# A change to a kernel

A Trainium2 kernel in raw Bass for eight cores. Each change is traced through the code before it is run; then its result is given, and at the end why.

## The inputs

The reference program's inputs, by name, type and shape, before any split over the cores:

~~~text
x: float32 [8, 256, 128]
ctx_1024: float32 [8, 256, 128]
g_xattn: float32 [4]
g_ffn: float32 [4]
L0_xattn_igate_kernel: float32 [384, 4]
L0_xattn_igate_bias: float32 [4]
L0_xattn_fgate_kernel: float32 [384, 4]
L0_xattn_fgate_bias: float32 [4]
L0_xattn_rms_scale: float32 [32]
L0_ffn_router_w: float32 [128, 8]
L0_ffn_w1: float32 [8, 128, 512]
L0_ffn_b1: float32 [8, 512]
L0_ffn_w2: float32 [8, 512, 128]
L0_ffn_b2: float32 [8, 128]
L0_ffn_gamma: float32 [8, 128]
L0_ffn_beta: float32 [8, 128]
L1_xattn_Wq: float32 [128, 128]
L1_xattn_Wk: float32 [128, 128]
L1_xattn_Wv: float32 [128, 128]
L1_ffn_router_w: float32 [32, 128]
L1_ffn_router_bias: float32 [32]
L1_ffn_gate_w: float32 [32, 128, 128]
L1_ffn_up_w: float32 [32, 128, 128]
L1_ffn_down_w: float32 [32, 128, 128]
L1_ffn_sgate_w: float32 [512, 128]
L1_ffn_sup_w: float32 [512, 128]
L1_ffn_sdown_w: float32 [128, 512]
L2_xattn_Wq: float32 [128, 128]
L2_xattn_Wkv: float32 [16, 128]
L2_xattn_Wc: float32 [128, 128]
L2_ffn_q_w: float32 [128, 128]
L2_ffn_q_b: float32 [128]
L2_ffn_k_w: float32 [128, 64]
L2_ffn_k_b: float32 [64]
L2_ffn_v_w: float32 [128, 64]
L2_ffn_v_b: float32 [64]
L2_ffn_o_w: float32 [128, 128]
L2_ffn_o_b: float32 [128]
L2_ffn_router_w: float32 [128, 8]
L2_ffn_router_b: float32 [8]
L2_ffn_w1: float32 [8, 128, 256]
L2_ffn_b1: float32 [8, 256]
L2_ffn_w2: float32 [8, 256, 128]
L2_ffn_b2: float32 [8, 128]
L3_xattn_Wq: float32 [128, 128]
L3_xattn_bq: float32 [128]
L3_xattn_Wk: float32 [128, 128]
L3_xattn_bk: float32 [128]
L3_xattn_Wv: float32 [128, 128]
L3_xattn_bv: float32 [128]
L3_ffn_gate_w: float32 [8, 128]
L3_ffn_lb_bias: float32 [8]
L3_ffn_w1: float32 [8, 128, 128]
L3_ffn_w2: float32 [8, 128, 128]
L3_ffn_cfc: float32 [128, 128]
L3_ffn_cproj: float32 [128, 128]
~~~

## The kernel

This version passes the check below. Parts that the changes do not touch are left out, as marked.

~~~python
from contextlib import ExitStack
import numpy as np
import concourse.bass as bass
from concourse import mybir
F32 = mybir.dt.float32
F16 = mybir.dt.float16
BF16 = mybir.dt.bfloat16
U32 = mybir.dt.uint32
ALU = mybir.AluOpType
ACT = mybir.ActivationFunctionType
X_AXIS = mybir.AxisListType.X
CORES = 8
P = 128
N, D = 256, 128
T = N // P
NHEAD = 16
BLK = 32
HG = P // BLK
GROUPS = NHEAD // HG
NEG = -1e30
# ... lines 21 to 27 stand in the diff
WARM_OUT = (4, 1)
WARM_UP = 8
PIECE = 1024
RING = 4
class Steps:
    def __init__(self, sem):
        self.sem, self.n = sem, 0
    def inc(self, ins):
        ins.then_inc(self.sem, 1)
        self.n += 1
    def link(self, eng, ins):
        ins.then_inc(self.sem, 1)
        self.n += 1
        eng.wait_ge(self.sem, self.n)
class Ctx:
    pass
def ln_vector(nc, k, dve, i, prep=(), packs=()):
    st = k.dve_steps
    for t in range(T):
        ins = nc.vector.bn_stats(k.stats[:, t, :], k.x[:, t, :])
        st.inc(ins)
    dve.wait_ge(st.sem, st.n)
    for t in range(T):
        ins = nc.vector.bn_aggr(k.mv[:, t, :], k.stats[:, t, :])
# ... lines 52 to 65 left out
def warm_up(nc, k, products, bank=5):
    for _ in range(products):
        nc.tensor.matmul(k.ps[:, bank, :], k.shift_zeros[:, 0:P], k.shift_zeros[:, :], start=True, stop=True)
def ln_tensor(nc, k, pe, i, prep=(), after=None):
# ... lines 70 to 75 left out
    for t in range(T):
        pe.wait_ge(k.ln_xn, T * i + t + 1)
        nc.tensor.transpose(k.ps[:, 7, t * P:(t + 1) * P], k.xn[:, t, :], k.ident).then_inc(k.ln_tp, 1)
    if WARM_TURNED[i]:
        warm_up(nc, k, WARM_TURNED[i])
def ln_scalar(nc, k, act, i, prep=()):
# ... lines 82 to 85 left out
    act.wait_ge(k.ln_tp, T * (i + 1))
    nc.scalar.activation(k.xnT[:, :], k.ps[:, 7, 0:N], ACT.Copy).then_inc(k.ln_T, 1)
# ... lines 88 to 94 stand in the diff
        self.pieces = []
        for tag in ("l0f", "l1f", "l2f", "l3f"):
            cols = k.d[tag + "_up"].shape[1]
            for a in range(0, cols, PIECE):
                self.pieces.append((tag, a, min(PIECE, cols - a), k.up_at[tag] + a))
        self.first = {tag: [p[0] for p in self.pieces].index(tag) for tag in ("l0f", "l1f", "l2f", "l3f")}
    def whole(self, nc, sp, name, dst, src):
        sp.dma_start(dst[:, :], src).then_inc(self.s[name], 16)
    def piece(self, nc, sp, p):
        tag, a, n, _ = self.pieces[p]
        if p >= RING:
            sp.wait_ge(self.s_lo, p - RING + 1)
        sp.dma_start(self.k.ring[:, p % RING, 0:n], self.k.d[tag + "_up"][:, a:a + n]).then_inc(self.s_piece[p % RING], 16)
    def make_hi(self, nc, act, p, part=0, parts=1, scale=True):
        _, _, n, at = self.pieces[p]
# ... lines 110 to 113 left out
        ins = nc.scalar.activation(self.k.w_hi[:, at + a:at + b], piece, ACT.Copy, scale=W_SCALE)
# ... lines 115 to 118 left out
    def make_lo(self, nc, pool, p, part=0, parts=1):
        _, _, n, at = self.pieces[p]
# ... lines 121 to 123 left out
        ins = nc.gpsimd.tensor_tensor(self.k.w_lo[:, at + a:at + b], self.k.ring[:, p % RING, a:b], self.k.w_hi[:, at + a:at + b],
                                      ALU.subtract)
        if part == parts - 1:
            ins.then_inc(self.s_lo, 1)
    def scale_lo(self, nc, dve, p):
        _, _, n, at = self.pieces[p]
        dve.wait_ge(self.s_hi, p + 1)
        nc.vector.scalar_tensor_tensor(self.k.w_lo[:, at:at + n], self.k.ring[:, p % RING, 0:n], W_SCALE, self.k.w_hi[:, at:at + n],
                                       ALU.mult, ALU.subtract).then_inc(self.s_lo, 1)
    def need(self, pe, tag, col):
        pe.wait_ge(self.s_lo, self.first[tag] + col // PIECE + 1)
    def sync(self, nc, sp, attentions):
# ... lines 136 to 138 left out
        sp.dma_start(k.ctx[:, :, :], d["ctx"].rearrange("(t p) d -> p t d", p=P)).then_inc(self.s["ctx"], 16)
        self.whole(nc, sp, "first", k.first, d["first"])
        sp.wait_ge(k.s_eps, 1)
        sp.dma_start(k.first_rows[0:4, :], d["first_rows"]).then_inc(self.s["first_rows"], 16)
        for name, dst in (("consts", k.consts), ("l1x", k.w["l1x"])):
# ... lines 144 to 146 left out
        for name, dst in (("l0f_aux", k.aux["l0f"]), ("l0f_dn", k.dn["l0f"]), ("l2x", k.w["l2x"])):
            self.whole(nc, sp, name, dst, d[name])
        for p in (RING, RING + 1):
            self.piece(nc, sp, p)
# ... lines 151 to 157 stand in the diff
        sp.wait_ge(k.l0f_downs, 8)
        for name in ("l2f_dn", "l3f_dn"):
            self.whole(nc, sp, name, k.dn[name[:3]], d[name])
# ... lines 161 to 163 left out
        sp.wait_ge(attentions[2].done, 1)
        attentions[3].place_keys(nc, sp)
def mlstm(nc, k, prep):
    NH, HD = 4, 32
# ... lines 168 to 174 left out
    wide = k.P32[:, 0, :]
# ... lines 176 to 181 left out
    cols = k.small[:, 0:4 * NH].rearrange("p (i t r) -> p i t r", i=2, t=T)
# ... lines 183 to 189 left out
    L = k.loads
# ... lines 191 to 193 left out
    def tensor(pe):
# ... lines 195 to 226 left out
        def turn(i, src):
# ... lines 228 to 255 left out
    def scalar(act):
        st = k.act_steps
# ... lines 258 to 269 left out
        L.make_hi(nc, act, 0, scale=False)
        act.wait_ge(s_top, 1)
        nc.scalar.activation(em, m_, ACT.Exp, scale=-1.0).then_inc(s_em, 1)
        L.make_hi(nc, act, 1, scale=False)
# ... lines 274 to 282 left out
        L.make_hi(nc, act, 2, scale=False)
        act.wait_ge(s_n, 1)
        nc.scalar.activation(squares, out[:, :, :, 0:HD], ACT.Square).then_inc(s_sq, 1)
        L.make_hi(nc, act, 3, 0, 2, scale=False)
        act.wait_ge(s_ss, 1)
        nc.scalar.activation(ss, ss, ACT.Sqrt).then_inc(s_rs, 1)
        L.make_hi(nc, act, 3, 1, 2, scale=False)
        act.wait_ge(L.s["consts"], 16)
        for p in prep:
            p.scalar(act)
    def pool(pool):
        pool.wait_ge(L.s["ctx"], 16)
        nc.gpsimd.tensor_copy(Vm[:, :, :, 0:HD], k.ctx[:, :, :].rearrange("p t (h e) -> p t h e", h=NH)).then_inc(s_v, 1)
    def vector(dve):
        st = k.dve_steps
        dve.wait_ge(L.s["x"], 16)
        ln_vector(nc, k, dve, 0)
        dve.wait_ge(L.s["early"], 16)
# ... lines 301 to 306 stand in the diff
        nc.vector.tensor_scalar(rms, k.rms_w, 1.0, float(np.sqrt(HD)), ALU.add, ALU.mult)
        dve.wait_ge(s_g, 1)
        st.link(dve, nc.vector.tensor_scalar(f_min, k.ps[f_row, 6, 0:N], k.gate_b[f_row, 1:2], None, ALU.add))
        nc.vector.scalar_tensor_tensor(e1, f_min, -1.0, f_min, ALU.mult, ALU.min).then_inc(s_abs, 1)
# ... lines 311 to 314 left out
        nc.vector.scalar_tensor_tensor(a_, k.ps[i_row, 6, 0:N], k.gate_b[i_row, 0:1], cs, ALU.add, ALU.subtract).then_inc(s_a, 1)
        dve.wait_ge(s_a, 1)
        st.link(dve, nc.vector.tensor_tensor_scan(top, a_, a_, -3e38, ALU.max, ALU.max))
        nc.vector.tensor_tensor(m_, cs, top, ALU.add).then_inc(s_top, 1)
        dve.wait_ge(k.s_fill, 1)
        nc.vector.tensor_scalar(ntop, top, -1.0, None, ALU.mult).then_inc(s_ntop, 1)
# ... lines 321 to 326 left out
        for r in range(NH):
# ... lines 328 to 331 left out
            nc.vector.scalar_tensor_tensor(cT[r % 2], k.ps[:, r, 0:W3], SCALE, dT[r % 2], ALU.mult, ALU.mult).then_inc(s_c, 1)
# ... lines 333 to 335 left out
        at = k.attn[:, :, :].rearrange("p t (h e) -> p t h e", h=NH)
# ... lines 337 to 343 left out
        nc.vector.tensor_tensor(ss, ss, flat, ALU.add).then_inc(s_ss, 1)
        nc.vector.tensor_tensor(at, summed, rms.rearrange("p (h e) -> p h e", h=NH).unsqueeze(1).to_broadcast([P, T, NH, HD]), ALU.mult)
        dve.wait_ge(s_rs, 1)
        st.link(dve, nc.vector.reciprocal(ss, ss))
# ... lines 348 to 353 stand in the diff
    def __init__(self, nc, k, tag, ln, E, K, kind, router, bias=None, guard=None):
        self.nc, self.k, self.tag, self.ln, self.E, self.K, self.kind = nc, k, tag, ln, E, K, kind
        self.router, self.bias, self.guard = router, bias, guard
        self.s_xh, self.s_xl, self.s_logits, self.s_arg, self.s_exp, self.s_G = k.feed_sems
        self.at = ("l0f", "l1f", "l2f", "l3f").index(tag) + 1
        E, K = self.E, self.K
        cut = lambda at, n: k.misc[:, at:at + T * n].rearrange("p (t e) -> p t e", t=T)
        self.pick, self.left = cut(0, E + 8), cut(96, E + 8)
        self.raw, self.ex, self.mask, self.pm = [cut(192 + 64 * i, E) for i in range(4)]
# ... lines 363 to 370 left out
    def turned_scalar(self, act):
        nc, k = self.nc, self.k
        act.wait_ge(k.ln_tp, T * (self.ln + 1))
        nc.scalar.activation(k.xh[:, :], k.ps[:, 7, 0:N], ACT.Copy).then_inc(self.s_xh, 1)
# ... lines 375 to 395 left out
    def pick_vector(self, dve):
        nc, st, E, K = self.nc, self.k.dve_steps, self.E, self.K
# ... lines 398 to 420 left out
    def weigh_vector(self, dve, midway=None, scale=1.0):
        nc, k, st, E = self.nc, self.k, self.k.dve_steps, self.E
        one, ex, pm = self.one, self.ex, self.pm
        by_token = one.unsqueeze(2).to_broadcast([P, T, E])
        dve.wait_ge(self.s_exp, self.at)
        if self.kind == "softmax_top":
            st.link(dve, nc.vector.scalar_tensor_tensor(pm, ex, 1.0, self.mask, ALU.add, ALU.mult))
            nc.vector.tensor_scalar(k.G[:, :, 0:E], pm, 0.5 * scale, None, ALU.mult).then_inc(self.s_G, 1)
            dve.wait_ge(self.s_G, self.at)
            return
        if self.kind == "sigmoid":
            st.link(dve, nc.vector.tensor_scalar(ex, ex, 1.0, None, ALU.add))
            st.link(dve, nc.vector.reciprocal(ex, ex))
        if self.kind == "softmax_all":
            nc.vector.tensor_tensor(pm, ex, self.mask, ALU.mult)
            st.link(dve, nc.vector.tensor_reduce(one, ex, X_AXIS, ALU.add))
            st.link(dve, nc.vector.reciprocal(one, one))
            st.link(dve, nc.vector.tensor_tensor(pm, pm, by_token, ALU.mult))
        else:
            st.link(dve, nc.vector.tensor_tensor(pm, ex, self.mask, ALU.mult))
        if midway is not None:
            midway()
        st.link(dve, nc.vector.tensor_reduce(one, pm, X_AXIS, ALU.add))
        if self.guard is not None:
            st.link(dve, nc.vector.tensor_scalar(one, one, self.guard[1], None, self.guard[0]))
        st.link(dve, nc.vector.reciprocal(one, one))
        nc.vector.scalar_tensor_tensor(k.G[:, :, 0:E], pm, scale, by_token, ALU.mult, ALU.mult).then_inc(self.s_G, 1)
        dve.wait_ge(self.s_G, self.at)
    def up(self, pe, out, col):
        nc, k = self.nc, self.k
        at = k.up_at[self.tag] + col
# ... lines 452 to 454 left out
def normed_experts(nc, k, ln, prep=(), packs=()):
    tag, E, NF, R = "l0f", 8, 4, 2
    a, L = k.aux[tag], k.loads
    router, b1, gamma, b2, beta = a[:, 0:8], a[:, 8:40], a[:, 40:1064], a[:, 1064:2088], a[:, 2088:2216]
# ... lines 459 to 467 left out
    s_up, s_act, s_xb, s_R, s_var, s_rs, s_gtp, s_gT, s_beta = [k.sem(f"{tag}_{n}") for n in (
        "up", "hidden", "residual", "summed", "var", "rstd", "gates_tp", "gates_T", "beta")]
    s_dn, k.l0f_var = k.l0f_downs, s_var
    bank = lambda e, b: k.ps[:, b, 0:N]
    down = lambda e: k.ps[:, 4 + e % R, 0:N].rearrange("p (t d) -> p t d", t=T)
    def tensor(pe):
# ... lines 474 to 478 left out
        def downs(e):
            pe.wait_ge(s_act, NF * (e + 1))
            if e == 0:
                pe.wait_ge(L.s["l0f_dn"], 16)
            if e >= R:
                pe.wait_ge(s_R, e - R + 1)
            for t in range(T):
                for b in range(NF):
                    w2 = k.dn[tag][:, (e * NF + b) * P:(e * NF + b + 1) * P]
                    ins = nc.tensor.matmul(down(e)[:, t, :], H[e % R][:, b, t * P:(t + 1) * P], w2, start=(b == 0), stop=(b == NF - 1))
            ins.then_inc(s_dn, 1)
# ... lines 490 to 508 left out
    def scalar(act):
# ... lines 510 to 514 left out
        for e in range(E):
            if e >= R:
                act.wait_ge(s_dn, e - R + 1)
            for b in range(NF):
                i = e * NF + b
                act.wait_ge(s_up, i + 1)
                nc.scalar.activation(H[e % R][:, b, :], k.ps[:, b, 0:N], ACT.Gelu, bias=b1[:, i:i + 1],
                                     scale=1.0 / W_SCALE).then_inc(s_act, 1)
# ... lines 523 to 546 left out
    def vector(dve):
        st = k.dve_steps
# ... lines 549 to 581 left out
        for e in range(E + 1):
            if e < E:
                stats(e)
            if e == 4:
                dve.wait_ge(s_beta, 1)
                st.link(dve, nc.vector.tensor_tensor(acc, acc, k.ps[:, 7, 0:N].rearrange("p (t d) -> p t d", t=T), ALU.add))
            if e:
                weighted(e - 1)
# ... lines 590 to 675 stand in the diff
    def ups(self, pe, u):
        k, f = self.k, self.f
        banks = self.banks(u)
        k.loads.need(pe, self.tag, (max(b for _, bs in banks for b in bs) + 1) * P - 1)
        if u >= self.ring:
            if self.kind == "gelu":
                pe.wait_ge(self.s_act, 2 * (u - self.ring + 1))
            else:
                pe.wait_ge(self.s_raw, u - self.ring + 1)
        for bank, blocks in banks:
            for i, b in enumerate(blocks):
# ... lines 687 to 699 stand in the diff
        f.exp_scalar(act)
        per = len(self.banks(0))
        for s in self.steps():
            if s < U:
                bank, n = self.banks(s)[0][0], self.cols(s)
# ... lines 705 to 711 stand in the diff
                                             ACT.Gelu, bias=self.b1[:, b:b + 1], scale=1.0 / W_SCALE).then_inc(self.s_act, 1)
                else:
                    if s >= 2:
# ... lines 715 to 726 stand in the diff
            nc.scalar.preload_act_table_set("sqrt_and_others")
    def pool(self, pool):
        for _, p in self.make:
            self.k.loads.make_lo(self.nc, pool, p)
    def hidden(self, dve, u):
# ... lines 732 to 796 stand in the diff
        g.tensor(pe)
    def scalar(act):
# ... lines 799 to 812 left out
        ins = nc.scalar.activation(a.V[:, t, :, 0:a.dv], values_psum(k, a, bank, t), ACT.Copy)
    return ins
class ContextKeys:
    def __init__(self, nc, k, a, part, bank, place=None):
        self.nc, self.k, self.a, self.part, self.bank = nc, k, a, part, bank
# ... lines 818 to 833 left out
    def scalar(self, act):
        nc, k, a = self.nc, self.k, self.a
        act.wait_ge(self.s_p, self.place + 1)
        if self.groups:
# ... lines 838 to 841 left out
            for g, kk in self.groups:
                hi = k.hi[:, 4 + g % 2, :]
# ... lines 844 to 850 left out
    def vector(self, dve):
# ... lines 852 to 857 left out
        for g, kk in self.groups:
            hi = k.hi[:, 4 + g % 2, :]
# ... lines 860 to 866 left out
        self.nc, self.k, self.a, self.biased, self.banks = nc, k, a, biased, banks
# ... lines 868 to 883 left out
        for part in (0, 2):
# ... lines 885 to 896 left out
class Attention:
# ... lines 898 to 900 left out
    def __init__(self, nc, k, n, tag, ln, kd, dv, scale, w, K, V, in_sem, keys, bias=None, bias_v=None, done=None):
        self.done, self.after, self.split = done, None, None
        self.nc, self.k, self.n, self.tag, self.ln, self.kd, self.dv, self.scale = nc, k, n, tag, ln, kd, dv, scale
# ... lines 904 to 925 left out
        self.MT = [k.ps[:, b, N:N + P].bitcast(F16) for b in (6, 6, 7, 6)]
# ... lines 927 to 953 left out
        ins = nc.tensor.matmul(self.q_psum(g), self.w["q"][:, g * P:(g + 1) * P], k.xnT[:, :], start=True, stop=True)
# ... lines 955 to 979 left out
    def turn(self, pe, g):
        nc, k = self.nc, self.k
        pe.wait_ge(self.s_nm, self.b_nm + g + 1)
        if g:
            pe.wait_ge(self.s_qa, self.b_qa + g)
# ... lines 985 to 991 stand in the diff
        if hc == 0:
            pe.wait_ge(self.s_qa, self.b_qa + g + 1)
# ... lines 994 to 1008 left out
        at = 2 * (g % 2)
# ... lines 1010 to 1015 left out
    def turn_out(self, pe, g):
        nc, k = self.nc, self.k
        pe.wait_ge(self.s_ot, self.b_ot + g + 1)
        for t in range(T):
            ins = nc.tensor.transpose(k.ps[:, 2 + t, g * P:(g + 1) * P], self.OS[g][:, t * P:(t + 1) * P], k.ident)
        if g == GROUPS - 1:
            ins.then_inc(self.s_otp, 1)
# ... lines 1023 to 1029 stand in the diff
        if self.mqa:
            self.score_context(pe)
        for g in range(2 if self.keys == "ctx" else 3):
# ... lines 1033 to 1044 left out
        for u in range(self.UNITS):
# ... lines 1046 to 1063 left out
                self.max_scores(pe, g + 1, (3,) if g else (2, 3))
            if hc == 1 and g >= 1:
                self.weigh(pe, g - 1)
# ... lines 1067 to 1076 stand in the diff
        if self.bias is not None and g == 0:
            act.wait_ge(self.s_sb, 1)
# ... lines 1079 to 1144 left out
        nc, k, st = self.nc, self.k, self.k.dve_steps
# ... lines 1146 to 1160 left out
    def vector(self, dve):
        nc, k, st, dv = self.nc, self.k, self.k.dve_steps, self.dv
# ... lines 1163 to 1187 left out
        ins = nc.vector.tensor_tensor(self.attn, self.O[:, :, :, 0:dv], self.rs.unsqueeze(3).to_broadcast([P, T, NHEAD, dv]), ALU.mult)
        if self.done is not None:
            ins.then_inc(self.done, 1)
        else:
            st.link(dve, ins)
    def select_sems(self):
        k, tag = self.k, self.tag
        self.s_score, self.s_oh, self.s_ohtp, self.s_ohT, self.s_sel, self.s_chosen = [
            k.sem(f"{tag}_{x}") for x in ("context_scores", "onehot", "onehot_tp", "onehot_T", "selected", "chosen")]
        as_f16 = lambda u: k.P32[:, u, 0:N].bitcast(F16)
        self.oh = as_f16(0).rearrange("p (t m) -> p t m", t=T)
        self.ohT = as_f16(1).rearrange("p (m q) -> p m q", m=T)
        self.chosen_keys = k.ps[:, 1, 0:N]
        self.ohTp = k.ps[:, 6, 0:N].bitcast(F16)
# ... lines 1202 to 1205 left out
    def choose(self, pe):
        nc, k = self.nc, self.k
# ... lines 1208 to 1214 stand in the diff
            ins = nc.tensor.matmul(self.chosen_keys, k.Kc[:, m, :], self.ohT[:, m, :], start=(m == 0), stop=(m == T - 1))
        ins.then_inc(self.s_sel, 1)
# ... lines 1217 to 1223 left out
    def choice_scalar(self, act):
        nc, k = self.nc, self.k
        act.wait_ge(self.s_ohtp, 1)
        nc.scalar.activation(k.P32[:, 1, 0:N].bitcast(F16), self.ohTp, ACT.Copy).then_inc(self.s_ohT, 1)
# ... lines 1228 to 1231 left out
        nc.scalar.activation(self.V[:, :, 0, 0:8], k.ps[:, 0, 0:T * 8].rearrange("p (t e) -> p t e", t=T),
                             ACT.Copy).then_inc(self.s_chosen, 1)
    def choice_vector(self, dve):
        nc, k, st = self.nc, self.k, self.k.dve_steps
# ... lines 1236 to 1250 left out
def attention_stage(nc, k, a, add, prep=(), pieces=(), after=None):
# ... lines 1252 to 1269 left out
def projected_attention_stage(nc, k, a, add, w_out, later, prep=()):
# ... lines 1271 to 1349 left out
    out, at = {}, 0
# ... lines 1351 to 1354 left out
def program(nc, d, out):
    with ExitStack() as ctx:
        k = Ctx()
        k.d = d
        def sb(name, shape, dt=F32):
            return ctx.enter_context(nc.sbuf_tensor(name, shape, dt))
        k.sem = lambda name: ctx.enter_context(nc.semaphore(name))
        k.x, k.xn, k.ctx, k.attn = [sb(n, [P, T, D]) for n in ("x", "xn", "ctx", "attn")]
# ... lines 1363 to 1365 left out
        k.early = sb("early", [P, sum(EARLY.values())])
        k.consts, k.ones = sb("consts", [P, sum(CONSTS.values())]), sb("ones", [1, P])
        k.Qs, k.hi = sb("Qs", [P, GROUPS, N], F16), sb("hi", [P, GROUPS + 2, N], F16)
        k.first = k.hi[:, :, :].rearrange("p g n -> p (g n)").bitcast(F32)[:, 0:sum(FIRST.values())]
        k.first_rows = k.Qs[:, :, :].rearrange("p g n -> p (g n)").bitcast(F32)[:, 0:sum(FIRST_ROWS.values())]
        e = {**views(k.early, EARLY), **views(k.consts, CONSTS), **views(k.first, FIRST), **views(k.first_rows, FIRST_ROWS)}
# ... lines 1372 to 1379 stand in the diff
        k.aux = {"l0f": sb("l0f_aux", [P, L0F_AUX])}
        cols = {t: (d[t + "_up"].shape[1], d[t + "_dn"].shape[1]) for t in ("l0f", "l1f", "l2f", "l3f")}
        k.w_hi, k.w_lo = [sb(n, [P, cols["l0f"][0] + cols["l1f"][0]], F16) for n in ("w_hi", "w_lo")]
        downs = sb("w_down", [P, cols["l0f"][1] + cols["l1f"][1]])
        k.up_at, k.dn, at = {}, {}, [0, 0]
# ... lines 1385 to 1387 left out
        at = [0, 0]
# ... lines 1389 to 1391 left out
        k.ring = sb("ring", [P, RING, PIECE])
        k.KZ, context_keys = sb("KZ", [P, GROUPS, HG, N], F16), sb("K", [P, GROUPS, N], F16)
        k.Qaug, k.NM = sb("Qaug", [P, 2, N], F16), sb("NM", [P, 2, T, P], F16)
# ... lines 1395 to 1397 left out
        own_keys = k.PL[:, 2:3, :].rearrange("p a (g n) -> p (a g) n", g=GROUPS)
        k.shift_zeros = k.NM[:, :, :, :].rearrange("p r t n -> p (r t n)")
# ... lines 1400 to 1418 stand in the diff
        pairs = lambda a, b: [(e, e + 1) for e in range(a, b, 2)]
        l1, l2, l3 = [k.loads.first[t] for t in ("l1f", "l2f", "l3f")]
        att = [Attention(nc, k, 0, "l1x", 2, 8, 8, float(1 / np.sqrt(8.0)), w["l1x"], context_keys, V8, "l1x", "ctx"),
               Attention(nc, k, 1, "l2x", 4, 8, 8, float(1 / np.sqrt(8.0)), w["l2x"], None, V1, "l2x", "chosen", done=k.sem("l2x_attn")),
               Attention(nc, k, 2, "l2m", 5, 4, 4, 0.5, w["l2m"], own_keys, V4, "l2m", "own", bias=w["l2m"]["bias"],
                         bias_v=w["l2m"]["bias_v"], done=k.sem("l2m_attn")),
# ... lines 1425 to 1431 left out
        gated = [Gated(nc, k, "l1f", "swiglu", 3, pairs(0, 36), (0, 1), feed[0], ln=3,
                       make=list(zip((4, 6, 8, 10, 12, 13, 14, 15, 16), range(l1 + 4, len(k.loads.pieces))))),
                 Gated(nc, k, "l2f", "gelu", 5, [(e,) for e in range(8)], (), feed[1], b1=w["l2m"]["b1"],
                       b2=w["l2m"]["b2"][0:8, :], src=latent),
                 Gated(nc, k, "l3f", "relu2", 7, [(0,)] + pairs(1, 9), (0,), feed[2], ln=7, done=k.s_done)]
        early = [ContextKeys(nc, k, att[0], part, (1, 2, 0)[part], place) for place, part in enumerate((2, 0, 1))]
# ... lines 1438 to 1443 left out
        with nc.Block() as block:
            @block.sync
            def _(sp):
# ... lines 1447 to 1452 left out
            def _(pe):
# ... lines 1454 to 1456 left out
            def _(act):
# ... lines 1458 to 1460 left out
            def _(dve):
# ... lines 1462 to 1464 left out
            def _(pool):
                nc.gpsimd.memset(k.first_rows, 0.0)
                nc.gpsimd.memset(k.ln_eps[:, :], LN_EPS).then_inc(k.s_eps, 1)
# ... lines 1468 to 1474 stand in the diff
                    nc.gpsimd.memset(V[:, :, :, dv:dv + 1], 1.0)
                    nc.gpsimd.memset(V[:, :, :, dv + 1:BLK], 0.0)
                Vm = k.P32[:, 2, 0:T * 4 * 33].rearrange("p (t h e) -> p t h e", t=T, h=4)
                nc.gpsimd.memset(Vm[:, :, :, 32:33], 1.0).then_inc(k.s_fill, 1)
                pool.wait_ge(k.s_fill, 2)
                nc.gpsimd.memset(k.Kc[:, :, :].rearrange("p t (j r) -> p (t j) r", r=BLK)[:, :, 0:2], SHIFT)
                nc.gpsimd.memset(k.KZ[:, :, :, :].rearrange("p g j n -> p (g j n)").bitcast(F32), 0.0).then_inc(k.s_fill, 1)
                for stage in stages:
                    stage["gpsimd"](pool)
def joined(spec, parts):
    a = np.zeros((P, sum(spec.values())), np.float32)
    at = 0
    for name, width in spec.items():
        part = parts[name]
# ... lines 1489 to 1491 left out
def layouts(i):
# ... lines 1493 to 1496 left out
    def blocks(a, kd):
# ... lines 1498 to 1514 left out
    for n, (kd, lo) in enumerate(((8, 2), (8, 1), (4, 2), (4, 1))):
        signs[:, n] = np.where((row >= 2 + lo * kd) & (row < 2 + (lo + 1) * kd), -1.0, np.where((row < 2) & (lo == 1), 1.0, 0.0))
    o["early"] = joined(EARLY, dict(
        ident=np.eye(P), gates=np.repeat(np.stack([f(i["g_xattn"]), f(i["g_ffn"])], 1).reshape(1, 8), P, 0),
        gate_w=gate_w.reshape(P, -1), gate_b=gate_b))
    o["first"] = joined(FIRST, dict(
        rms=np.repeat(np.tile(f(i["L0_xattn_rms_scale"]), 4).reshape(1, D), P, 0),
        mask=np.concatenate([tri, np.zeros((P, P)), tri], 1)))
    o["consts"] = joined(CONSTS, dict(
# ... lines 1524 to 1533 stand in the diff
    four = lambda a: f(a).reshape(4, P, D)
    o["l0f_aux"] = np.concatenate([f(i["L0_ffn_router_w"]), hidden_cols(i["L0_ffn_b1"]), spread(i["L0_ffn_gamma"]),
                                   spread(i["L0_ffn_b2"]), joined(dict(beta=D), dict(beta=f(i["L0_ffn_beta"])))], 1)
    o["l0f_up"], o["l0f_dn"] = first(i["L0_ffn_w1"]), tile_rows(i["L0_ffn_w2"])
    gate, up = [np.concatenate([tr(four(i[f"L1_ffn_{s}"])), tr(i[f"L1_ffn_{e}"])], 1) for s, e in (("sgate_w", "gate_w"), ("sup_w", "up_w"))]
# ... lines 1539 to 1558 left out
def kernel(**inputs):
# ... lines 1560 to 1562 left out
    shared = {n: np.ascontiguousarray(a) for n, a in layouts(inputs).items()}
# ... lines 1564 to 1573 left out
~~~

## The check

Each version is built for the chip and then run in the instruction-level simulator with its race detector on. The run must end, and the outputs must be finite and agree with the reference within bounds. A version can fail by a data race, a semaphore race, a deadlock, NaN or inf, wrong values, a read of memory that it has not written, or a refusal by the build. The simulator fills memory that was never written with NaN and refuses most reads of bytes that still belong to an earlier tile.

## Change 1, to the kernel above

~~~diff
--- before.py
+++ after.py
@@ -21,7 +21,6 @@
 BIG = 3e38
 LN_EPS = 1e-5
 SHIFT = 1024.0
-G_SCALE = 1024.0
 W_SCALE = 64.0
 WARM = (0, 9, 10, 9, 8, 2, 9, 13)
 WARM_TURNED = (0, 3, 2, 3, 2, 2, 2, 3)
@@ -88,7 +87,7 @@
 class Loads:
     def __init__(self, nc, k):
         self.k = k
-        self.s = {n: k.sem("in_" + n) for n in ("x", "early", "ctx", "first", "first_rows", "consts", "l0f_aux", "l0f_dn", "l1x", "l1f_dn", "gating", "l2x",
+        self.s = {n: k.sem("in_" + n) for n in ("x", "early", "ctx", "first", "first_rows", "consts", "l0f_aux", "l0f_dn", "l1x", "l1f_dn", "l2x",
                                                 "l2m", "l3x", "l2f_dn", "l3f_dn")}
         self.s_piece = [k.sem(f"in_piece{i}") for i in range(RING)]
         self.s_hi, self.s_lo = k.sem("piece_hi"), k.sem("piece_lo")
@@ -151,7 +150,7 @@
         attentions[0].place_keys(nc, sp)
         for p in (RING + 2, RING + 3):
             self.piece(nc, sp, p)
-        for name, dst in (("gating", k.gating), ("l2m", k.w["l2m"]), ("l3x", k.w["l3x"]), ("l1f_dn", k.dn["l1f"])):
+        for name, dst in (("l2m", k.w["l2m"]), ("l3x", k.w["l3x"]), ("l1f_dn", k.dn["l1f"])):
             self.whole(nc, sp, name, dst, d[name])
         for p in range(2 * RING, self.first["l2f"]):
             self.piece(nc, sp, p)
@@ -301,6 +300,7 @@
         nc.vector.tensor_tensor(wg[:, 1], wg[:, 1], wg[:, 2], ALU.add).then_inc(s_wkv, 1)
         nc.vector.memset(zero, 0.0)
         nc.vector.tensor_copy(k.identb[:, :], k.ident)
+        nc.vector.tensor_copy(k.identh[:, :], k.ident).then_inc(k.s_identh, 1)
         dve.wait_ge(L.s["consts"], 16)
         dve.wait_ge(L.s["first"], 16)
         nc.vector.tensor_copy(k.cmask[:, :], k.mask).then_inc(s_mask, 1)
@@ -348,6 +348,7 @@
         r4 = ss.rearrange("p (t h) -> p t h", h=NH).unsqueeze(3).to_broadcast([P, T, NH, HD])
         st.link(dve, nc.vector.tensor_tensor(at, at, r4, ALU.mult))
         dve.wait_ge(k.s_tanh, 1)
+        nc.vector.tensor_scalar(k.tanh_mix[:, :], k.tanh_g[:, 5:6], 0.3, None, ALU.mult)
         st.link(dve, nc.vector.scalar_tensor_tensor(k.x[:, :, :], k.attn[:, :, :], k.tanh_g[:, 0:1], k.x[:, :, :], ALU.mult, ALU.add))
     return dict(tensor=tensor, scalar=scalar, gpsimd=pool, vector=vector)
 class Feed:
@@ -590,86 +591,72 @@
         st.link(dve, nc.vector.scalar_tensor_tensor(k.x[:, :, :], acc, k.tanh_g[:, 1:2], k.x[:, :, :], ALU.mult, ALU.add))
     return dict(tensor=tensor, scalar=scalar, gpsimd=pool, vector=vector)
 class Gated:
-    LAGS = {"swiglu": (5, 4, 4), "gelu": (3, 2, 1), "relu2": (4, 4, 4)}
+    LAG = 2
     def __init__(self, nc, k, tag, kind, gi, units, shared, feed, b1=None, b2=None, make=(), ln=None, src=None, done=None):
         self.done = done
         self.nc, self.k, self.tag, self.kind, self.gi, self.f = nc, k, tag, kind, gi, feed
         self.units, self.shared, self.b1, self.b2, self.make, self.ln, self.src = units, shared, b1, b2, make, ln, src
-        self.ring = 2 if kind == "swiglu" else 4
-        self.LAG, *self.turn = self.LAGS[kind]
+        self.ring = 3 if kind == "swiglu" else 4
         self.RAW = self.LAG + 2
-        self.s_up, self.s_act, self.s_raw, self.s_bc, self.s_h, self.s_dn = [k.sem(f"{tag}_{n}") for n in (
-            "up", "act", "hidden", "gates_wide", "gated", "down")]
-        self.s_parts, self.s_Gtp, self.s_GT = k.gated_sems
-        self.at = ("l1f", "l2f", "l3f").index(tag) + 1
+        self.s_up, self.s_act, self.s_raw, self.s_dn, self.s_sum, self.s_Gtp, self.s_GT, self.s_b2 = [k.sem(f"{tag}_{n}") for n in (
+            "up", "act", "hidden", "down", "added", "gates_tp", "gates_T", "output_bias")]
         flat = k.P32[:, :, :].rearrange("p a b -> p (a b)")
         self.raw = [flat[:, i * 512:(i + 1) * 512] for i in range(self.RAW)]
-        self.gated = [k.PH_f32[:, i * 512:(i + 1) * 512] for i in range(2)]
         self.sg = [k.PL_f32[:, i * 512:(i + 1) * 512] for i in range(2)]
-        self.y = k.ps[:, 6:8, 0:D]
-        self.GTp = k.ps[0:2 * 32, 5, 384:512].bitcast(F16)
-        self.wide = lambda u: k.ps[:, 4 + u % 2, :]
+        at = 6 if kind == "swiglu" else 4
+        self.y = lambda u: k.ps[:, at + u % 2, :]
+        self.scale = k.tanh_mix[:, 0:1] if kind == "gelu" else k.tanh_g[:, gi:gi + 1]
     def cols(self, u):
         return N * (2 if self.kind == "gelu" else len(self.units[u]))
-    def gated_before(self, u):
-        return sum(1 for v in range(u) if v not in self.shared)
     def banks(self, u):
         es = self.units[u]
         if self.kind == "swiglu":
-            return [(2 * (u % 2), [2 * e for e in es]), (2 * (u % 2) + 1, [2 * e + 1 for e in es])]
+            at = 2 * (u % self.ring)
+            return [(at, [2 * e for e in es]), (at + 1, [2 * e + 1 for e in es])]
         return [(u % 4, [2 * es[0], 2 * es[0] + 1] if self.kind == "gelu" else es)]
-    def downs(self, u):
+    def sums(self, u):
         es = self.units[u]
-        return [(2 * es[0] + i, i) for i in range(2)] if self.kind == "gelu" else [(e, i) for i, e in enumerate(es)]
+        if self.kind == "gelu":
+            return [[(2 * es[0] + i, i) for i in range(2)]]
+        if u in self.shared:
+            return [[(e, i) for i, e in enumerate(es)]]
+        return [[(e, i)] for i, e in enumerate(es)]
     def steps(self):
         return range(len(self.units) + self.LAG)
     def tensor(self, pe):
-        nc, k, f, L, U = self.nc, self.k, self.f, self.k.loads, len(self.units)
+        nc, k, f, U = self.nc, self.k, self.f, len(self.units)
         f.logits_tensor(pe, *((k.ln_T, self.ln + 1) if self.src is None else (self.src.s_out, 1)))
         pe.wait_ge(f.s_xh, f.at)
         pe.wait_ge(f.s_xl, f.at)
         for s in self.steps():
             if s < U:
                 self.ups(pe, s)
-            if s == self.turn[0]:
+            if s >= self.LAG:
+                self.down(pe, s - self.LAG)
+            if self.b2 is not None and s == self.LAG:
                 self.turn_gates(pe)
-                for u in self.shared:
-                    self.down(pe, u)
-                pe.wait_ge(self.s_GT, self.at)
-            u = s - self.LAG + 1
-            if 0 <= u < U and u not in self.shared:
-                n = self.gated_before(u)
-                if n >= 2:
-                    pe.wait_ge(self.s_h, n - 1)
-                es = self.units[u]
-                for i, e in enumerate(es):
-                    g = e - len(self.shared_experts())
-                    ins = nc.tensor.matmul(self.wide(n)[:, i * N:(i + 1) * N], k.one_hot[:, g * P:(g + 1) * P], k.GT2[:, :],
-                                           start=True, stop=True)
-                ins.then_inc(self.s_bc, 1)
-            u = s - self.LAG
-            if u >= 0 and u not in self.shared:
-                self.down(pe, u)
-        if self.b2 is not None:
-            for t in range(T):
-                ins = nc.tensor.matmul(self.y[:, t, :], k.GTf[0:8, t * P:(t + 1) * P], self.b2, start=False, stop=True)
-            ins.then_inc(self.s_dn, 1)
+            if self.b2 is not None and s == self.LAG + 1:
+                pe.wait_ge(self.s_GT, 1)
+                for t in range(T):
+                    ins = nc.tensor.matmul(k.ps[:, 7, t * P:(t + 1) * P], k.GTf[0:8, t * P:(t + 1) * P], self.b2, start=True, stop=True)
+                ins.then_inc(self.s_b2, 1)
     def down(self, pe, u):
         nc, k = self.nc, self.k
         if u == 0:
             pe.wait_ge(k.loads.s[self.tag + "_dn"], 16)
-        if u in self.shared:
+        if self.kind == "gelu":
+            pe.wait_ge(self.s_act, 2 * u + 2)
+        else:
             pe.wait_ge(self.s_raw, u + 1)
-            h = self.raw[u % self.RAW]
-        else:
-            n = self.gated_before(u)
-            pe.wait_ge(self.s_h, n + 1)
-            h = self.gated[n % 2]
-        for blk, i in self.downs(u):
-            last = u == len(self.units) - 1 and (blk, i) == self.downs(u)[-1] and self.b2 is None
+        if u >= 2:
+            pe.wait_ge(self.s_sum, u - 1)
+        h, y = self.raw[u % self.RAW], self.y(u)
+        for n, blocks in enumerate(self.sums(u)):
             for t in range(T):
-                ins = nc.tensor.matmul(self.y[:, t, :], h[:, i * N + t * P:i * N + (t + 1) * P], k.dn[self.tag][:, blk * P:(blk + 1) * P],
-                                       start=(u == 0 and i == 0), stop=last)
+                for blk, i in blocks:
+                    ins = nc.tensor.matmul(y[:, n * N + t * P:n * N + (t + 1) * P], h[:, i * N + t * P:i * N + (t + 1) * P],
+                                           k.dn[self.tag][:, blk * P:(blk + 1) * P], start=((blk, i) == blocks[0]),
+                                           stop=((blk, i) == blocks[-1]))
         ins.then_inc(self.s_dn, 1)
     def shared_experts(self):
         return [e for u in self.shared for e in self.units[u]]
@@ -687,13 +674,10 @@
                 ins = f.up(pe, k.ps[:, bank, i * N:(i + 1) * N], b * P)
             ins.then_inc(self.s_up, 1)
     def turn_gates(self, pe):
-        nc, k = self.nc, self.k
-        pe.wait_ge(self.s_parts, self.at)
-        for t in range(T):
-            ins = nc.tensor.transpose(self.GTp[:, t * P:(t + 1) * P], k.G2[:, t, :], k.identh)
-        if self.b2 is not None:
-            for t in range(T):
-                ins = nc.tensor.transpose(k.ps[0:8, 5, t * P:(t + 1) * P], k.G[:, t, 0:8], k.ident)
+        nc, k, f = self.nc, self.k, self.f
+        pe.wait_ge(f.s_G, f.at)
+        for t in range(T):
+            ins = nc.tensor.transpose(k.ps[0:8, 6, t * P:(t + 1) * P], k.G[:, t, 0:8], k.ident)
         ins.then_inc(self.s_Gtp, 1)
     def scalar(self, act):
         nc, k, f, U = self.nc, self.k, self.f, len(self.units)
@@ -705,7 +689,7 @@
                 act.wait_ge(self.s_up, per * s + 1)
                 if self.kind == "gelu":
                     if s >= self.RAW:
-                        act.wait_ge(self.s_h, s - self.RAW + 1)
+                        act.wait_ge(self.s_dn, s - self.RAW + 1)
                     for i in range(2):
                         b = self.units[s][0] * 2 + i
                         nc.scalar.activation(self.raw[s % self.RAW][:, i * N:(i + 1) * N], k.ps[:, bank, i * N:(i + 1) * N],
@@ -715,12 +699,9 @@
                         act.wait_ge(self.s_raw, s - 1)
                     nc.scalar.activation(self.sg[s % 2][:, 0:n], k.ps[:, bank, 0:n],
                                          ACT.Silu if self.kind == "swiglu" else ACT.Relu, scale=1.0 / W_SCALE).then_inc(self.s_act, 1)
-            if s == self.turn[1]:
-                act.wait_ge(self.s_Gtp, self.at)
-                ins = nc.scalar.activation(k.GT2[0:64, :], self.GTp, ACT.Copy)
-                if self.b2 is not None:
-                    ins = nc.scalar.activation(k.GTf[0:8, :], k.ps[0:8, 5, 0:N], ACT.Copy, scale=1.0 / G_SCALE)
-                ins.then_inc(self.s_GT, 1)
+            if self.b2 is not None and s == self.LAG + 1:
+                act.wait_ge(self.s_Gtp, 1)
+                nc.scalar.activation(k.GTf[0:8, :], k.ps[0:8, 6, 0:N], ACT.Copy).then_inc(self.s_GT, 1)
             for p in [p for at, p in self.make if at == s]:
                 k.loads.make_hi(nc, act, p)
         if self.done is None:
@@ -732,65 +713,54 @@
         nc, k, n = self.nc, self.k, self.cols(u)
         dve.wait_ge(self.s_act, u + 1)
         dve.wait_ge(self.s_up, len(self.banks(0)) * (u + 1))
-        if u >= self.RAW and u - self.RAW in self.shared:
+        if u >= self.RAW:
             dve.wait_ge(self.s_dn, u - self.RAW + 1)
-        nc.vector.scalar_tensor_tensor(self.raw[u % self.RAW][:, 0:n], k.ps[:, self.banks(u)[-1][0], 0:n],
-                                       1.0 / W_SCALE if u in self.shared else 1.0 / W_SCALE / G_SCALE,
+        nc.vector.scalar_tensor_tensor(self.raw[u % self.RAW][:, 0:n], k.ps[:, self.banks(u)[-1][0], 0:n], 1.0 / W_SCALE,
                                        self.sg[u % 2][:, 0:n], ALU.mult, ALU.mult).then_inc(self.s_raw, 1)
-    def gate(self, dve, u):
-        nc, g, n = self.nc, self.gated_before(u), self.cols(u)
-        dve.wait_ge(self.s_bc, g + 1)
-        if self.kind == "gelu":
-            dve.wait_ge(self.s_act, 2 * (u + 1))
-        else:
-            dve.wait_ge(self.s_raw, u + 1)
-        if g >= 2:
-            before = [v for v in range(u) if v not in self.shared][g - 2]
-            dve.wait_ge(self.s_dn, before + 1)
-        raw, out, wide = self.raw[u % self.RAW], self.gated[g % 2], self.wide(g)
-        if self.kind == "gelu":
-            both = lambda v: v.rearrange("p (f n) -> p f n", f=2)
-            ins = nc.vector.scalar_tensor_tensor(both(out), both(raw), 1.0 / G_SCALE, wide[:, 0:N].unsqueeze(1).to_broadcast([P, 2, N]),
-                                                 ALU.mult, ALU.mult)
-        else:
-            ins = nc.vector.tensor_tensor(out[:, 0:n], raw[:, 0:n], wide[:, 0:n], ALU.mult)
-        ins.then_inc(self.s_h, 1)
-    def split_gates(self, dve):
-        nc, k, st, E = self.nc, self.k, self.k.dve_steps, self.f.E
-        G, hi, lo = k.G[:, :, 0:E], k.G2[:, :, 0:E], k.G2[:, :, 32:32 + E]
-        st.link(dve, nc.vector.tensor_copy(hi, G))
-        nc.vector.tensor_tensor(lo, G, hi, ALU.subtract).then_inc(self.s_parts, 1)
+    def add(self, dve, u):
+        nc, k, st = self.nc, self.k, self.k.dve_steps
+        dve.wait_ge(self.s_dn, u + 1)
+        last = u == len(self.units) - 1
+        for n, blocks in enumerate(self.sums(u)):
+            g = blocks[0][0] // 2 if self.kind == "gelu" else blocks[0][0] - len(self.shared_experts())
+            for t in range(T):
+                gate = self.scale if u in self.shared else k.G[:, t, g:g + 1]
+                ins = nc.vector.scalar_tensor_tensor(k.x[:, t, :], self.y(u)[:, n * N + t * P:n * N + (t + 1) * P], gate, k.x[:, t, :],
+                                                     ALU.mult, ALU.add)
+                if last and n == len(self.sums(u)) - 1 and self.done is not None:
+                    ins.then_inc(self.done, 1)
+            if last and n == len(self.sums(u)) - 1:
+                if self.done is None:
+                    st.link(dve, ins)
+            elif n == len(self.sums(u)) - 1:
+                ins.then_inc(self.s_sum, 1)
+                dve.wait_ge(self.s_sum, u + 1)
+            else:
+                st.link(dve, ins)
     def vector(self, dve):
         nc, k, f, st, U = self.nc, self.k, self.f, self.k.dve_steps, len(self.units)
+        if self.kind == "gelu":
+            for t in range(T):
+                ins = nc.vector.scalar_tensor_tensor(k.x[:, t, :], k.xn[:, t, :], k.tanh_g[:, self.gi:self.gi + 1], k.x[:, t, :],
+                                                     ALU.mult, ALU.add)
+            st.link(dve, ins)
         f.pick_vector(dve)
         early = 0
         if self.kind != "gelu":
             self.hidden(dve, 0)
-            f.weigh_vector(dve, lambda: self.hidden(dve, 1), G_SCALE)
-            self.hidden(dve, 2)
-            self.split_gates(dve)
-            early = 3
+            f.weigh_vector(dve, lambda: self.hidden(dve, 1), self.scale)
+            early = 2
         else:
-            f.weigh_vector(dve, scale=G_SCALE)
-            self.split_gates(dve)
+            f.weigh_vector(dve, scale=self.scale)
         for s in self.steps():
             if early <= s < U and self.kind != "gelu":
                 self.hidden(dve, s)
-            u = s - self.LAG + 1
-            if 0 <= u < U and u not in self.shared:
-                self.gate(dve, u)
-        dve.wait_ge(self.s_dn, U + (self.b2 is not None))
-        for t in range(T):
-            y, x, tanh = self.y[:, t, :], k.x[:, t, :], k.tanh_g[:, self.gi:self.gi + 1]
-            if self.kind == "gelu":
-                mix = self.sg[0][:, t * P:(t + 1) * P]
-                st.link(dve, nc.vector.scalar_tensor_tensor(mix, y, 0.3, k.xn[:, t, :], ALU.mult, ALU.add))
-                y = mix
-            ins = nc.vector.scalar_tensor_tensor(x, y, tanh, x, ALU.mult, ALU.add)
-            if self.done is not None:
-                ins.then_inc(self.done, 1)
-            elif t == T - 1:
-                st.link(dve, ins)
+            if self.b2 is not None and s == U - 1:
+                dve.wait_ge(self.s_b2, 1)
+                st.link(dve, nc.vector.tensor_tensor(k.x[:, :, :], k.x[:, :, :], k.ps[:, 7, 0:N].rearrange("p (t d) -> p t d", t=T),
+                                                     ALU.add))
+            if s >= self.LAG:
+                self.add(dve, s - self.LAG)
 def gated_stage(nc, k, ln, g, prep=()):
     def tensor(pe):
         ln_tensor(nc, k, pe, ln, prep)
@@ -985,7 +955,7 @@
         if g == 3:
             pe.wait_ge(self.s_ot, self.b_ot + 1)
         for t in range(T):
-            ins = nc.tensor.transpose(self.MT[g][:, t * P:(t + 1) * P], k.NM[:, g % 2, t, :], k.identh)
+            ins = nc.tensor.transpose(self.MT[g][:, t * P:(t + 1) * P], k.NM[:, g % 2, t, :], k.identh[:, :])
         ins.then_inc(self.s_mt, 1)
     def scores_T(self, pe, u):
         nc, k, g, hc = self.nc, self.k, u // 2, u % 2
@@ -1023,7 +993,7 @@
     def tensor(self, pe):
         nc, k = self.nc, self.k
         pe.wait_ge(self.k.loads.s[self.in_sem], 16)
-        pe.wait_ge(self.k.loads.s["gating"], 16)
+        pe.wait_ge(self.k.s_identh, 1)
         pe.wait_ge(self.k.ln_T, self.ln + 1)
         if self.own:
             pe.wait_ge(self.k.s_fill, 4)
@@ -1067,10 +1037,11 @@
             if hc == 1 and g + 2 < GROUPS:
                 self.max_scores(pe, g + 2, (0, 1))
         pe.wait_ge(self.s_ex, self.b_ex + self.UNITS - 1)
-        for g in range(GROUPS - 1):
+        for g in range(GROUPS - 2):
             self.turn_out(pe, g)
         self.weigh(pe, GROUPS - 1)
-        self.turn_out(pe, GROUPS - 1)
+        for g in (GROUPS - 2, GROUPS - 1):
+            self.turn_out(pe, g)
     def proj_hi(self, act, g):
         nc, k = self.nc, self.k
         act.wait_ge(self.s_pj, self.b_pj + g + 1)
@@ -1208,7 +1179,7 @@
         pe.wait_ge(self.s_oh, 1)
         for m in range(T):
             for t in range(T):
-                ins = nc.tensor.transpose(self.ohTp[:, m * N + t * P:m * N + (t + 1) * P], self.oh[:, t, m * P:(m + 1) * P], k.identh)
+                ins = nc.tensor.transpose(self.ohTp[:, m * N + t * P:m * N + (t + 1) * P], self.oh[:, t, m * P:(m + 1) * P], k.identh[:, :])
         ins.then_inc(self.s_ohtp, 1)
         pe.wait_ge(self.s_ohT, 1)
         for m in range(T):
@@ -1372,8 +1343,7 @@
         k.ident, k.g_all, k.gate_w, k.gate_b, k.rms_w, k.mask, k.head_row = [e[n] for n in (
             "ident", "gates", "gate_w", "gate_b", "rms", "mask", "head_row")]
         k.signs, k.shift_rows, k.iota = e["signs"], e["shift"], e["iota"]
-        k.gating = sb("gating", [P, 33 * P], F16)
-        k.one_hot, k.identh = k.gating[:, 0:32 * P], k.gating[:, 32 * P:33 * P]
+        k.identh = sb("identh", [P, P], F16)
         packs = dict(l1x=L1X, l2x=L2X, l2m=L2M, l3x=L3X)
         k.w = {n: sb("w_" + n, [P, sum(spec.values())]) for n, spec in packs.items()}
         w = {n: views(k.w[n], spec) for n, spec in packs.items()}
@@ -1400,19 +1370,17 @@
         k.PH_f32, k.PL_f32 = [b[:, :, :].rearrange("p a b -> p (a b)").bitcast(F32) for b in (k.PH, k.PL)]
         V4 = k.PH_f32[:, 4 * N:8 * N].rearrange("p (t h e) -> p t h e", t=T, h=NHEAD)
         k.signed = sb("signed", [P, 16])
-        k.G, k.G2 = sb("G", [P, T, 32]), sb("G2", [P, T, 64], F16)
-        k.GT2, k.GTf = sb("GT2", [P, N], F16), sb("GTf", [8, N])
+        k.G, k.GTf = sb("G", [P, T, 32]), sb("GTf", [8, N])
         k.misc, k.small, k.idx_i = sb("misc", [P, 480]), sb("small", [P, 128]), sb("idx_i", [P, T * 8], U32)
         k.cmask = k.Qaug[:, :, :].rearrange("p r n -> p (r n)").bitcast(BF16)[:, 0:N + P]
         k.identb, k.tanh_g, k.mhalf = sb("identb", [P, P], BF16), sb("tanh_g", [P, 8]), sb("minus_half", [P, 8])
-        k.ln_eps = sb("ln_eps", [P, 1])
+        k.ln_eps, k.tanh_mix = sb("ln_eps", [P, 1]), sb("tanh_mix", [P, 1])
         k.ps = ctx.enter_context(nc.psum_tensor("ps", [P, 8, 512], F32))
         k.ln_var, k.ln_std, k.ln_xn, k.ln_tp, k.ln_T = [k.sem("ln_" + n) for n in ("var", "std", "xn", "tp", "T")]
-        k.s_fill, k.s_tanh, k.s_eps = [k.sem(n) for n in ("fill", "tanh", "eps")]
+        k.s_fill, k.s_tanh, k.s_eps, k.s_identh = [k.sem(n) for n in ("fill", "tanh", "eps", "identh")]
         k.l0f_downs, k.s_done, k.s_stored = k.sem("l0f_down"), k.sem("x_done"), k.sem("stored")
         k.dve_steps, k.act_steps = Steps(k.sem("dve_steps")), Steps(k.sem("act_steps"))
         k.feed_sems = [k.sem("feed_" + n) for n in ("x_hi", "x_lo", "logits", "exp_arg", "exp", "gates")]
-        k.gated_sems = [k.sem("gated_" + n) for n in ("gate_parts", "gates_tp", "gates_T")]
         k.attention_sems = [k.sem("att_" + n) for n in ("proj", "proj_hi", "packed", "max_scores", "maxima", "shifts", "turned",
                                                         "q_shifted", "scores_T", "probs", "weighed", "out_copied", "out_turned")]
         k.loads = Loads(nc, k)
@@ -1468,7 +1436,6 @@
                 nc.gpsimd.memset(k.PH_f32[:, N:2 * N], 0.0)
                 nc.gpsimd.memset(k.shift_zeros.bitcast(F32), 0.0).then_inc(k.s_fill, 1)
                 nc.gpsimd.memset(k.ones[:, :], 1.0)
-                nc.gpsimd.memset(k.GT2[:, :].bitcast(F32), 0.0)
                 nc.gpsimd.memset(k.mhalf[:, :], -0.5)
                 nc.gpsimd.memset(k.Kc[:, :, :].rearrange("p t n -> p (t n)").bitcast(F32), 0.0)
                 for V, dv in ((V8, 8), (V1, 8)):
@@ -1524,10 +1491,6 @@
         signs=signs, shift=np.where(row < 2, SHIFT, 0.0).reshape(P, 1),
         iota=np.repeat(np.arange(N).reshape(1, N), P, 0)))
     o["first_rows"] = head_row.reshape(4, -1)
-    one_hot = np.zeros((P, 32, P), np.float16)
-    for part in range(2):
-        one_hot[32 * part + np.arange(32), np.arange(32)] = 1.0
-    o["gating"] = np.concatenate([one_hot.reshape(P, -1), np.eye(P, dtype=np.float16)], 1)
     first = lambda a: f(a).transpose(1, 0, 2).reshape(D, -1)
     tr = lambda a: f(a).transpose(2, 0, 1)
     tile_rows = lambda a: f(a).reshape(a.shape[0], -1, P, D).transpose(2, 0, 1, 3).reshape(P, -1)
~~~

### Trace

1. Hunks in order.
- `G_SCALE` and the load `gating` go away.
- `k.identh` becomes its own [128,128] F16 tensor, written by a DVE `tensor_copy` that increments `s_identh`.
- `k.tanh_mix` = 0.3 * `tanh_g[:, 5:6]`.
- `Gated`: `LAG` 2, `RAW` 4, swiglu ring 3 (up banks 0-5), y banks 6/7 for swiglu and 4/5 otherwise. New per-tag semaphores appear, and `gate`, `split_gates` and the one-hot product go. `add` accumulates straight into `k.x`. The gelu bias goes through banks 6 and 7.
- Attention: wait on `s_identh`; `turn_out(2)` moves behind `weigh(3)`.
- `G2`, `GT2`, `gated_sems`, their memset and the host array `gating` go.

2. Identity. DVE waits `L.s["early"]`, then copies `k.ident` into `k.identh[:, :]` with `.then_inc(k.s_identh, 1)`. Each attention on PE begins with `pe.wait_ge(self.k.s_identh, 1)`. There is one increment and no reset, so each attention sees 1. The transposes in `turn` and `choose` come after it. The F16 copy of zeros and ones is exact. The old waits on `gating` and its increment both leave. Space shrinks by about 8 KiB per partition for `gating` alone.

3. `tanh_mix` is written after `dve.wait_ge(k.s_tanh, 1)`. The next DVE instruction is linked, and the first use is two stages later on the same FIFO engine. The gelu unit has gi=5, which matches column 5.

4. Swiglu, PE and DVE by hand. U=18. PE s=0: ups(0) in banks 0,1; s=1: banks 2,3; s=2: banks 4,5, then down(0), waiting `s_raw >= 1`, into bank 6. At s=3 ups(3) waits `s_raw >= 1` and takes banks 0,1; `hidden(0)` had read bank 1 and had waited `s_act`, so ScalarE was done with bank 0. down(1) waits `s_raw >= 2`, bank 7. At s=4, down(2) waits `s_raw >= 3` and `s_sum >= 1`, bank 6. DVE runs hidden(0), hidden(1) inside `weigh_vector`, then at s=2 hidden(2), add(0), which waits `s_dn >= 1`. Nothing it waits for stands behind it on PE. At s=9 hidden(9) waits `s_dn >= 6`, PE having issued down(5) at s=7. Last: down(17) waits `s_sum >= 16`, which add(15) gives at DVE s=17. No cycle.

5. Could `raw` be overwritten early? Slot u%4 is rewritten by hidden(u) after `s_dn >= u-3`, meaning down(u-4) completed. ScalarE reuses `sg[s % 2]` after `s_raw >= s-1`, which covers hidden(s-2). Both close.

6. PSUM flags. The new loop runs t outside blocks, with start on the first block and stop on the last. In a swiglu shared unit each t gives two products; the next t's start clears the bank's written bits, but the first group has ended and its data stay. No group is left open. Two 256-column halves fill exactly 512 columns. Values agree: shared units use `self.scale`, routed ones use G carrying the same factor.

7. Is the logits bank touched earlier than before? Banks 4-7 used to be held behind `s_parts`. Now swiglu ups(2) writes banks 4,5 with no wait on the pick, and down(0) follows hidden(0), which DVE issues after `pick_vector`. The logits destination is in left-out lines. Logits in bank 4 or 5 would collide; bank 6 would be covered by `s_raw >= 1`, since VectorE is strict FIFO. In the first expert stage banks 0-5 and 7 are busy, which suggests 6 but does not prove it. Bank 7's earlier layer-norm readers are covered by the PE waits on `s_xh` and `s_xl`.

8. DVE accumulation on `k.x`. In add(2): n=0, t=0 and t=1, with a link on t=1; then n=1, t=0 reads x[:,0]. The link waits for the later instruction's completion, and the Trainium skill's page "VectorE: DVE Perf Modes" warns of stale data in a same-engine read-after-write with no semaphore between. The t=1 instruction also stands between t=0's write and its reader, so FIFO plus the link closes it. The final n either counts `s_sum` and waits u+1, or, in the last unit, links or counts `done`. Increments up to add(16) total 17, as waited. Operands are one PSUM input, one SBUF input and a [P,1] pointer: legal.

9. Relu2. Nine/two-wide units: u=0 alone, then four pairs, U=5; up banks u%4, y banks 4,5. The last unit has n=1, t=0,1, giving two increments of `done`, as before.

10. Gelu. U=8. PE s=2: ups(2), down(0) after `s_act >= 2`, then `turn_gates` waits `f.s_G` and writes bank 6. PE s=3: ups(3), down(1), wait `s_GT >= 1`. ScalarE at s=3 needs `s_up` 4, already issued, then `s_Gtp` 1, and gives `s_GT`. Then bank 7 gets the bias product. ScalarE s=4 waits `s_dn >= 1`. DVE at s=7 waits `s_b2`, links the x addition, then add(5); add(4) before it had waited. No cycle. The algebra x + t*(xn + 0.3y) equals x + t*xn + 0.3t*y, bias included.

11. Gelu's moved read of `k.xn` now opens `vector`. The writer of that value is in left-out lines of `ln_vector`; whether it is linked before this call is not shown. The Trainium skill's warning on stale same-engine reads applies if it is not.

12. The scale is now an access pattern where it was 1024.0. In the common branch, `scalar_tensor_tensor(k.G..., pm, scale, by_token, ...)` takes a [P,1] scalar, which is legal. The `softmax_top` branch computes `0.5 * scale`, which an access pattern would not obviously support. That branch also ignores `midway`, so neither swiglu nor relu2 can use it: hidden(1) would be skipped. It belongs to the first stage or to gelu. The feeds' kinds are left out, so this stays open.

13. Attention order. PE now issues turn_out(0), turn_out(1), weigh(3), turn_out(2), turn_out(3). turn_out(2) still waits `s_ot` for its own group, and the increment remains on group 3. It is only later than before, so banks 2,3 are written no sooner. The exact waits of `weigh` are left out; no printed wait on `s_otp` stands ahead of it.

14. Removed names: `GT2`'s memset had no increment, so the `s_fill` counts stay. Semaphores grow by about three; the total cannot be formed.

15. Weighing. No printed line closes into a failure. The riskiest new access is the swiglu write of y and the early banks, closed for y by `pe.wait_ge(self.s_raw, u + 1)` and `pe.wait_ge(self.s_sum, u - 1)`. The open points are `0.5 * scale` for gelu, the logits bank and the early `k.xn` read. The forecast is a pass, with a build error in `0.5 * scale` as the main alternative.

Verdict before the run: it passes the check (chance of passing: 66 in 100).

### Result

The version failed with a data race.

~~~text
PsumBankConflict: PSUM bank conflict (core 0): DVE READ(ps) and the earlier PE WRITE(ps) both use PSUM bank 5, partitions 0-31, and nothing orders them: the earlier instruction is PE instruction #1078 and engine DVE is only synchronized with PE instructions through #1069.
Prior Instruction I-1619 :  PE Matmult out=[dt.float32@ps_set+2560:[[4096, 128], [1, 512]]] in=[dt.float16@NM_set:[[512, 128], [1, 512]], dt.float16@NM_set:[[512, 128], [1, 128]]] start_tensor_calc=True stop_tensor_calc=True tile_size=(128, 128) tile_position=(0, 0) 
Current Instruction I-3314 : DVE TensorScalarPtr wait:S[l2f_down]>=8 out=[dt.float32@x_set:[[256, 128], [1, 128]]] in=[dt.float32@ps_set+2560:[[4096, 128], [1, 128]], dt.float32@G_set+7:[[64, 128], [1, 1]], dt.float32@x_set:[[256, 128], [1, 128]]] op0=AluOpType.mult reverse0=False op1=AluOpType.add reverse1=False apply_transpose=False is_tensor_scalar_addr=False is_scalar_tensor_tensor=True is_tensor_tensor_scan=False negate_second_output=False 
~~~

## Trying a fix

The DVE instruction is `add(7)` of `l2f`: it waits `l2f_down` >= 8 and reads `self.y(7)`, bank 4 + 7 % 2 = 5, with gate `G_set+7`. The PE write is a `warm_up` product: both operands lie in `shift_zeros`, and `bank=5` is the default. DVE knows PE through #1069; #1078 is nine further, matching `WARM[6]` = 9, so the call is likely that of the next `ln_tensor`. After `down(7)` no printed wait holds PE for the last two adds. The change set this off by `at = 6 if kind == "swiglu" else 4`; y formerly lay in banks 6 and 7. Bank 4 is no refuge: `down(7)` waits only for `add(5)`. A repair must make PE wait for `add(7)`, so its last instruction can count `s_sum`. `relu2` has no later stage; swiglu's y avoids bank 5.

~~~diff
--- before.py
+++ after.py
@@ -641,4 +641,6 @@
                     ins = nc.tensor.matmul(k.ps[:, 7, t * P:(t + 1) * P], k.GTf[0:8, t * P:(t + 1) * P], self.b2, start=True, stop=True)
                 ins.then_inc(self.s_b2, 1)
+        if self.b2 is not None:
+            pe.wait_ge(self.s_sum, U)
     def down(self, pe, u):
         nc, k = self.nc, self.k
@@ -730,7 +732,6 @@
                 if last and n == len(self.sums(u)) - 1 and self.done is not None:
                     ins.then_inc(self.done, 1)
-            if last and n == len(self.sums(u)) - 1:
-                if self.done is None:
-                    st.link(dve, ins)
+            if last and n == len(self.sums(u)) - 1 and self.done is not None:
+                pass
             elif n == len(self.sums(u)) - 1:
                 ins.then_inc(self.s_sum, 1)
~~~

`s_sum` now reaches 8 for `l2f`, once per unit, and PE waits for 8 before the next stage, so both y banks are read before `warm_up` writes. `add(7)` needs only `s_dn` >= 8, already issued, so no cycle forms. DVE still waits on its own last write, through `s_sum` instead of `dve_steps`. Swiglu reaches 18; `relu2` keeps its two `done` increments. The remaining risk is a fault later in `l3x` or `l3f` that this one hid. Chance of passing: 84 in 100.

The patched version passed the check.

The run confirms that the `s_sum` wait removes the conflict and that no second fault shows; the patched version was not run on a chip. It cures the fault; in return PE holds all of its next stage until `add(7)` has finished. "no printed wait holds PE for the last two adds" overlooks the wait on `ln_xn`, which likely comes only after the warm-up. The call that uses `WARM` is in left-out lines, so its place rests on the instruction numbers and on `WARM[6]`. "A repair must make PE wait" is too narrow: y could use a bank free of warm-ups.

## Why change 1 failed

The rule is that a PE write and a VectorE read of one PSUM bank and quadrant need an order between them. It comes from the message and the Trainium skill's page "PSUM — Partial Sum Buffer". On a chip the harm is `PSUM_COLLISION` and wrong reads when the two overlap, or wrong values when a dummy product is written over y(7) before it is read.

Before the change y lay in banks 6 and 7, which `warm_up` leaves alone at its default `bank=5`. The gate reads of bank 5 preceded `s_h`, and the last down product waited for it.

The trace in hindsight. Steps 7 and 10 missed it. Step 7 asked only about banks on entry to a swiglu stage. Step 10 ended gelu with "No cycle", which tests for deadlock and not for who writes bank 5 after `down(7)`. Step 15 then said that no printed line closes into a failure, and called swiglu's y closed by `pe.wait_ge(self.s_sum, u - 1)`. Gelu shares that wait, which guards the buffer two units back and not the last two reads of a stage.

Step 3 also miscounts: `tanh_mix` is written in the first stage and first used in `l2f`, several stages later and not two. That has no part in the failure.

Step 12 left `0.5 * scale` open and step 15 made a build error the main alternative. This build was not refused, since the simulator reached `l2f`. The pass of the patched version shows no fault at the other two open points either, the logits bank and the early `k.xn` read. The recounts of steps 2, 8 and 14 hold: 8,192 bytes less, 17 `s_sum` increments, three more semaphores.

To carry over. When a change moves accumulators to other PSUM banks, list every PE writer of those banks, dummy warm-up products included. Then check that the last reads of those banks in a stage are ordered before the next stage's writes to the same banks.
